# A change to a kernel

A Trainium2 kernel in Tile for eight cores. Each change is traced through the code before it is run; then its result is given, and at the end why.

## The inputs

From the reference program:

~~~python
kernel_name = 'mk_sandwich_d1_jaxref_r4_2019e7'
~~~

The reference program's inputs, by name, type and shape, before any split over the cores:

~~~text
L0_attn_x: bfloat16 [4, 1024, 512]
L0_attn_w_qkv: bfloat16 [1536, 512]
L0_attn_b_qkv: bfloat16 [1536]
L0_attn_w_out: bfloat16 [512, 512]
L0_attn_b_out: bfloat16 [512]
L0_ffn_router_weight: bfloat16 [8, 512]
L0_ffn_gate_up_proj: bfloat16 [8, 704, 512]
L0_ffn_down_proj: bfloat16 [8, 512, 352]
L0_ffn_sh_gate_w: bfloat16 [1408, 512]
L0_ffn_sh_up_w: bfloat16 [1408, 512]
L0_ffn_sh_down_w: bfloat16 [512, 1408]
L0_ffn_shared_gate_w: bfloat16 [1, 512]
~~~

## The kernel

This version passes the check below. Parts that the changes do not touch are left out, as marked.

~~~python
import math
import ml_dtypes
import numpy as np
from concourse import bass, mybir
from concourse.libnrt import PhysicalAddress, get_dma_mask_from_physical, logical_to_physical_core_id
ALL = ("core_a", "core_b", "hbm")
BF = mybir.dt.bfloat16
HF = mybir.dt.float16
F32 = mybir.dt.float32
U32 = mybir.dt.uint32
I32 = mybir.dt.int32
ACT = mybir.ActivationFunctionType
ALU = mybir.AluOpType
AX = mybir.AxisListType
RG = [list(range(8))]
EPS = 1e-5
NT = 15
ROW = 514
FAR = 1 << 20
def input_shard_spec():
    return {
        "L0_attn_x": (("core_a", "core_b"), "hbm", None),
        "L0_ffn_gate_up_proj": (ALL, None, None),
        "L0_ffn_down_proj": (ALL, None, None),
        "L0_ffn_sh_gate_w": (ALL, None),
        "L0_ffn_sh_up_w": (ALL, None),
        "L0_ffn_sh_down_w": (ALL, None),
    }
def _consts():
# ... lines 30 to 35 left out
    mask = np.zeros((128, 4, 4, 128))
# ... lines 37 to 50 left out
    ones_h = np.ones((128, 128), hf)
    hfc = np.concatenate(
        [ident_h, qdec.reshape(128, 512).astype(hf), upper, ones_h, mask.reshape(128, 2048).astype(hf)], axis=1
    )
    bfc = np.eye(128).astype(ml_dtypes.bfloat16)
    odd = np.zeros((128, 8))
    odd[:, 1::2] = 1.0
    iota8 = np.tile(np.arange(8.0), (128, 1))
    e = np.arange(8)
    tri = np.tile(((e[None, :] < e[:, None]) * 1.0).reshape(1, 64), (128, 1))
    thr = np.tile(np.arange(4) * 128.0, (128, 1))
    jv = np.tile(np.arange(16.0), (128, 1))
    fc = np.concatenate([lamn.reshape(128, 512), kdec, odd, iota8, tri, thr, jv], axis=1).astype(np.float32)
    pair = (np.arange(2)[None, :, None] * 512 + np.arange(4)[None, None, :] * 128 + np.arange(128)[:, None, None])
    pair = pair.reshape(128, 8).astype(np.uint32)
    init = np.zeros((128, ROW // 2), np.uint32)
    init[:, ROW // 2 - 1] = FAR
    return hfc, bfc, fc, pair, init
def kernel(tc, ins, outs):
    nc = tc.nc
    PE = mybir.EngineType.PE
# ... lines 72 to 79 left out
    hS = nc.dram_tensor("hS", [NT * 128, ROW], HF)
    yD = nc.dram_tensor("yD", [1024, 512], BF)
# ... lines 82 to 85 left out
    ):
        att_cm = tc.sbuf_pool(name="att", bufs=1)
        att = att_cm.__enter__()
        pid = nc.vector.partition_id()
        def psum(shape, dt, name):
            return ps.tile(shape, dt, tag="ps", name=name)
        def psum2(shape, dt, name):
            return ps.tile(shape, dt, tag="sc", name=name)
        order = tc.manual_schedule()
        order.__enter__()
        xs = per.tile([128, 4, 512], BF, name="xs")
        xv = x[:, :, :].rearrange("a (t p) h -> p (a t) h", p=128)
        nc.sync.dma_start(out=xs[:, 0:2], in_=xv[:, 0:2])
        nc.sync.dma_start(out=xs[:, 2:4], in_=xv[:, 2:4])
        hfc = per.tile([128, 2944], HF, name="hfc_s")
        nc.sync.dma_start(out=hfc[:, 0:128], in_=hfc_d[:, 0:128])
        b12 = att.tile([12, 128], BF, name="b12")
        nc.scalar.dma_start(out=b12[:], in_=ins["L0_attn_b_qkv"][:].rearrange("(a b) -> a b", a=12))
        bfc = per.tile([128, 128], BF, name="bfc_s")
        nc.scalar.dma_start(out=bfc[:], in_=bfc_d[:, :])
        wqkv = per.tile([128, 4, 1536], BF, tag="wqkv", name="wqkv")
# ... lines 107 to 109 left out
        vbias = att.tile([128, 512], BF, name="vbias")
        nc.sync.dma_start(out=vbias[:], in_=ins["L0_attn_b_qkv"][1024:1536].unsqueeze(0).broadcast_to([128, 512]))
        fc = per.tile([128, 512 + 16 + 8 + 8 + 64 + 4 + 16], F32, name="fc_s")
        nc.sync.dma_start(out=fc[:], in_=fc_d[:, :])
        nc.sync.dma_start(out=hfc[:, 128:2944], in_=hfc_d[:, 128:2944])
        m_gu = att.tile([128, 4, 2, 176], BF, name="m_gu")
        nc.sync.dma_start_transpose(out=m_gu[:, :, 0, :], in_=ins["L0_ffn_sh_gate_w"][:, :])
        nc.sync.dma_start_transpose(out=m_gu[:, :, 1, :], in_=ins["L0_ffn_sh_up_w"][:, :])
        m_egu = att.tile([128, 4, 704], BF, name="m_egu")
        nc.sync.dma_start_transpose(out=m_egu[:], in_=ins["L0_ffn_gate_up_proj"][0, :, :])
        m_sd = per.tile([128, 11, 64], BF, name="m_sd")
        nc.sync.dma_start_transpose(out=m_sd[:], in_=ins["L0_ffn_sh_down_w"][:, :])
        wout = att.tile([128, 4, 512], BF, name="wout")
        nc.sync.dma_start_transpose(out=wout[:], in_=ins["L0_attn_w_out"][:, :])
        ednat = att.tile([128, 4, 352], BF, name="ednat")
# ... lines 125 to 127 left out
        rwn = att.tile([9, 512], BF, name="rwn")
        nc.sync.dma_start(out=rwn[0:8, :], in_=ins["L0_ffn_router_weight"][:, :])
        nc.sync.dma_start(out=rwn[8:9, :], in_=ins["L0_ffn_shared_gate_w"][:, :])
        obias = att.tile([1, 512], BF, name="obias")
        nc.sync.dma_start(out=obias[:], in_=ins["L0_attn_b_out"][:].rearrange("(a b) -> a b", a=1))
        pairt = per.tile([128, 8], U32, name="pairt")
        nc.sync.dma_start(out=pairt[:], in_=pair_d[:, :])
        initt = att.tile([128, ROW // 2], U32, name="initt")
        nc.sync.dma_start(out=initt[:], in_=init_d[:, :])
        ident = hfc[:, 0:128]
        qdec = hfc[:, 128:640].rearrange("p (g c) -> p g c", g=4)
        upper = hfc[:, 640:768]
        ones_h = hfc[:, 768:896]
        mask = hfc[:, 896:2944].rearrange("p (a b) -> p a b", a=4)
# ... lines 142 to 145 left out
        tri = fc[:, 544:608].rearrange("p (a b) -> p a b", a=8)
        thr = fc[:, 608:612]
        jv = fc[:, 612:628]
        neghalf = per.tile([128, 4], F32, name="neghalf")
        nc.gpsimd.memset(neghalf[:], -0.5)
        ones = per.tile([1, 128], BF, name="ones")
        nc.gpsimd.memset(ones[:], 1.0)
        bd = att.tile([128, 4, 4, 128], HF, name="bd")
        nc.gpsimd.memset(bd[:], 0.0)
        sloc = att.tile([128, 5, 128], F32, name="sloc")
        nc.gpsimd.memset(sloc[:, 0, :], 0.0)
        nc.scalar.activation(neghalf[:, 3:4], neghalf[:, 0:1], ACT.Copy)
        warm = psum([128, 512], F32, "warm")
        for _ in range(10):
            nc.tensor.matmul(warm[:], bd[:, 0, 0, :], bd[:, 0].rearrange("p g f -> p (g f)"), start=True, stop=True)
        a_gu = per.tile([128, 8, 8, 176], BF, name="a_gu")
        a_egu = per.tile([128, 8, 4, 704], BF, name="a_egu")
        a_ed = per.tile([128, 8, 3, 512], BF, name="a_ed")
        a_st = per.tile([128, 8, 128], HF, name="a_st")
        m_ed = att.tile([128, 3, 512], BF, name="m_ed")
        m_st = per.tile([128, 128], HF, name="m_st")
        def rstd_of(var, rstd, k):
            ve = wk.tile([128, k], F32, tag=f"ve{k}", name="ve")
            nc.vector.tensor_scalar_add(ve[:], var, EPS)
            nc.gpsimd.tensor_tensor(out=rstd, in0=ve[:], in1=neghalf[:, 0:k], op=ALU.pow)
        def stats(src, mv):
            st = wk.tile([128, 6], F32, tag="st", name="st", bufs=4)
            nc.vector.bn_stats(out=st[:], in_=src)
            nc.vector.bn_aggr(out=mv, in_=st[:])
        u = per.tile([128, 4, 512], F32, name="u")
        sh2 = per.tile([128, 4], F32, name="sh2")
        hT = per.tile([128, 4, 512], HF, name="hT")
        rw_s = per.tile([128, 4, 16], BF, name="rw_s")
        sig = per.tile([128, 4], F32, name="sig")
        w12 = per.tile([128, 2, 4], F32, name="w12")
        posu = per.tile([128, 2, 4], U32, name="posu")
        ej = per.tile([1, 16], I32, name="ej")
        if True:
            zk = att.tile([128, 2 * 4 * ROW], HF, tag="zk", name="zk")
            zT = zk[:, 0:2048].rearrange("p (a b) -> p a b", a=4)
            kd = zk[:, 2048:4096].rearrange("p (a b) -> p a b", a=4)
            mv1 = att.tile([128, 4, 2], F32, name="mv1")
            rs1 = att.tile([128, 4], F32, name="rs1")
            zs = []
            def znorm(t):
                z = wk.tile([128, 512], HF, tag="z", name="z", bufs=4)
                nc.vector.tensor_scalar(
                    out=z[:], in0=xs[:, t, :], scalar1=mv1[:, t, 0:1], scalar2=rs1[:, t : t + 1],
                    op0=ALU.subtract, op1=ALU.mult,
                )
                zs.append(z)
# ... lines 197 to 210 left out
            sems = cc.sems
            def bcast(k, dst, src, pattern, cc=cc, sems=sems):
                inc = cc.remote_dma_broadcast_einops(dst, src, remote_sem=sems[k], repeat=pattern)
                cc.wait_inc(sems[k], inc, acquire=[dst])
            bt = psum2([128, 12], BF, "bt")
            nc.tensor.transpose(bt[:], b12[:], bfc[0:12, 0:12])
            bcol = att.tile([128, 12], F32, name="bcol")
            nc.scalar.copy(bcol[:], bt[:])
            for t in range(4):
                tp = psum([128, 4, 128], HF, "tp")
                for hc in range(4):
                    nc.tensor.transpose(tp[:, hc, :], zs[t][:, hc * 128 : hc * 128 + 128], ident)
                nc.scalar.copy(zT[:, :, t * 128 : t * 128 + 128], tp[:])
            qT = att.tile([128, 4, 512], HF, name="qT")
            qdT = att.tile([128, 4, 512], HF, name="qdT")
            kT = att.tile([128, 4, 512], HF, name="kT")
            vv = att.tile([128, 4, 512], HF, name="vv")
            for g in range(4):
                pk = psum2([128, 512], F32, "pk")
                for hc in range(4):
                    nc.tensor.matmul(
                        pk[:], wqkv[:, hc, 512 + g * 128 : 640 + g * 128], zT[:, hc, :], start=hc == 0, stop=hc == 3
                    )
                nc.scalar.activation(kT[:, g, :], pk[:], ACT.Identity, bias=bcol[:, 4 + g : 5 + g])
            def vproj(t):
                pv = psum([128, 512], F32, "pv")
                for hc in range(4):
                    nc.tensor.matmul(
                        pv[:], zT[:, hc, t * 128 : t * 128 + 128], wqkv[:, hc, 1024:1536], start=hc == 0, stop=hc == 3
                    )
                nc.vector.tensor_tensor(out=vv[:, t, :], in0=pv[:], in1=vbias[:], op=ALU.add)
            def kdecay(n):
                tk = psum2([128, 16, 32], HF, "tk")
                for g in range(4):
                    nc.tensor.transpose(
                        tk[:, 4 * g : 4 * g + 4, :].rearrange("p a b -> p (a b)"), kT[:, g, n * 128 : n * 128 + 128], ident
                    )
                nc.vector.tensor_tensor(
                    out=kd[:, n, :].rearrange("p (h d) -> p h d", h=16),
                    in0=tk[:],
                    in1=kdec.unsqueeze(2).broadcast_to([128, 16, 32]),
                    op=ALU.mult,
                )
            def qproj(g):
                pq = psum([128, 512], F32, "pq")
                for hc in range(4):
                    nc.tensor.matmul(
                        pq[:], wqkv[:, hc, g * 128 : g * 128 + 128], zT[:, hc, :], start=hc == 0, stop=hc == 3
                    )
                nc.scalar.activation(qT[:, g, :], pq[:], ACT.Identity, bias=bcol[:, g : g + 1])
            def qdecay(g):
                nc.vector.tensor_tensor(
                    out=qdT[:, g, :].rearrange("p (n c) -> p n c", n=4),
                    in0=qT[:, g, :].rearrange("p (n c) -> p n c", n=4),
                    in1=qdec[:, g : g + 1, :].broadcast_to([128, 4, 128]),
                    op=ALU.mult,
                )
# ... lines 268 to 283 left out
            for n in range(1, 4):
                tmp = wk.tile([128, 128], F32, tag="stmp", name="stmp")
# ... lines 286 to 290 left out
            par = att.tile([128, 1], F32, name="par")
# ... lines 292 to 298 left out
            mvo = att.tile([128, 4, 2], F32, name="mvo")
            r2 = att.tile([128, 4], F32, name="r2")
            mvu = att.tile([128, 4, 2], F32, name="mvu")
            r3 = att.tile([128, 4], F32, name="r3")
            sTms, oaccs, aTs, pos_ = {}, {}, {}, {}
            def scores(n):
                cs = slice(n * 128, n * 128 + 128)
                sTm = sTms[n] = att.tile([128, 4, 512], HF, tag="sTm", name="sTm", bufs=2)
                sc = [psum2([128, 4, 128], F32, f"sc{j}") for j in range(4)]
                for j in range(4):
                    rw = slice(32 * j, 32 * j + 32)
                    for g in range(4):
                        nc.tensor.matmul(sc[j][:, g, :], kT[rw, g, cs], qT[rw, g, cs], start=True, stop=True)
                for j in range(4):
                    src = sc[j][:].rearrange("p g c -> p (g c)")
                    if j:
                        raw = att.tile([128, 512], HF, tag="raw", name="raw", bufs=2)
                        nc.scalar.copy(raw[:], src)
                        nc.vector.tensor_tensor(out=sTm[:, j, :], in0=raw[:], in1=mask[:, j, :], op=ALU.mult)
                    else:
                        nc.vector.tensor_tensor(out=sTm[:, j, :], in0=src, in1=mask[:, j, :], op=ALU.mult)
            def intra(n):
                oacc = oaccs[n] = psum([128, 4, 128], F32, "oacc")
                for j in range(4):
                    for g in range(4):
                        h = 4 * g + j
                        nc.tensor.matmul(
                            oacc[32 * j : 32 * j + 32, g, :],
                            vv[:, n, h * 32 : h * 32 + 32],
                            sTms[n][:, j, g * 128 : g * 128 + 128],
                            start=g == 0, stop=False, skip_group_check=True,
                        )
            def states():
                carry = att.tile([128, 4, 128], F32, name="carry")
                nc.vector.scalar_tensor_tensor(
                    out=carry[:],
                    in0=a_st[:, bass.ds(pid & 6, 1), :].broadcast_to([128, 4, 128]),
                    scalar=par[:],
                    in1=lamn.rearrange("p (n f) -> p n f", n=4),
                    op0=ALU.mult, op1=ALU.mult,
                )
                nc.vector.tensor_add(carry[:], carry[:], sloc[:, 0:4])
                for j in range(4):
                    rw = slice(32 * j, 32 * j + 32)
                    dst = bd[rw].rearrange("p n g f -> p (n g) f")[:, :, 32 * j : 32 * j + 32]
                    src = carry[rw].rearrange("p n (g d) -> p (n g) d", g=4)
                    if j % 2:
                        nc.vector.tensor_copy(dst, src)
                    else:
                        nc.scalar.copy(dst, src)
            def inter(n):
                cs = slice(n * 128, n * 128 + 128)
                for g in range(4):
                    nc.tensor.matmul(
                        oaccs[n][:, g, :], bd[:, n, g, :], qdT[:, g, cs], start=False, stop=g == 3, skip_group_check=True
                    )
                aT = aTs[n] = att.tile([128, 4, 128], HF, tag="aT", name="aT", bufs=2)
                nc.scalar.copy(aT[:], oaccs[n][:])
            def proj(t):
                po = pos_[t] = psum([128, 512], F32, "po")
                nc.tensor.matmul(po[:], ones[:], obias[:], start=True, stop=False)
                for g in range(4):
                    nc.tensor.matmul(po[:], aTs[t][:, g, :], wout[:, g, :], start=False, stop=g == 3)
                stats(po[:], mvo[:, t, :])
                rstd_of(mvo[:, t, 1:2], r2[:, t : t + 1], 1)
            def resid(t):
                nc.vector.scalar_tensor_tensor(
                    out=u[:, t, :], in0=pos_[t][:], scalar=r2[:, t : t + 1], in1=xs[:, t, :], op0=ALU.mult, op1=ALU.add
                )
                stats(u[:, t, :], mvu[:, t, :])
                rstd_of(mvu[:, t, 1:2], r3[:, t : t + 1], 1)
            nms = {}
            def norm(t):
                nm = wk.tile([128, 1], F32, tag="nm", name="nm")
                nc.vector.scalar_tensor_tensor(
                    out=nm[:], in0=mvu[:, t, 0:1], scalar=-1.0, in1=r3[:, t : t + 1], op0=ALU.mult, op1=ALU.mult
                )
                nc.scalar.activation(
                    hrow[:, 0, t, 0:512], u[:, t, :], ACT.Identity, bias=nm[:], scale=r3[:, t : t + 1]
                )
                nc.vector.scalar_tensor_tensor(
                    out=sh2[:, t : t + 1], in0=mvo[:, t, 0:1], scalar=-1.0, in1=r2[:, t : t + 1],
                    op0=ALU.mult, op1=ALU.mult,
                )
                nc.gpsimd.tensor_copy(hrow[:, 1, t, 0:512], hrow[:, 0, t, 0:512])
            def htrans(t):
                tp2 = psum([128, 4, 128], HF, "tp2")
                for hc in range(4):
                    nc.tensor.transpose(tp2[:, hc, :], hrow[:, 0, t, hc * 128 : hc * 128 + 128], ident)
                nc.scalar.copy(hT[:, :, t * 128 : t * 128 + 128], tp2[:])
            gv = a_gu[:].rearrange("p a r k -> p a (r k)")
            acts = []
            def shared_gu(half, lo, hi):
                if not acts:
                    acts.append(per.tile([128, 11, 512], BF, tag="wqkv", name="act"))
                act = acts[0]
                ts = slice(half * 256, half * 256 + 256)
                for b in range(lo, hi):
                    bs = slice(b * 128, b * 128 + 128)
                    pg = psum2([128, 256], F32, "pg")
                    pu = psum2([128, 256], F32, "pu")
                    for hc in range(4):
                        nc.tensor.matmul(pg[:], gv[:, 2 * hc, bs], hT[:, hc, ts], start=hc == 0, stop=hc == 3)
                    for hc in range(4):
                        nc.tensor.matmul(pu[:], gv[:, 2 * hc + 1, bs], hT[:, hc, ts], start=hc == 0, stop=hc == 3)
                    sg = wk.tile([128, 256], BF, tag="sg", name="sg", bufs=2)
                    nc.scalar.activation(sg[:], pg[:], ACT.Silu)
                    nc.vector.tensor_mul(act[:, b, ts], pu[:], sg[:])
            def own_down():
                for b, lo in enumerate((0, 128, 224)):
                    td = psum([128, 4, 128], BF, "td")
                    for a in range(4):
                        nc.tensor.transpose(td[:, a, :], ednat[:, a, lo : lo + 128], bfc[:])
                    nc.scalar.copy(m_ed[:, b, :], td[:].rearrange("p a b -> p (a b)"))
                nc.gpsimd.memset(m_ed[0:32, 2, :], 0.0)
                rT = psum([128, 4, 16], BF, "rT")
                for hc in range(4):
                    nc.tensor.transpose(rT[:, hc, 0:9], rwn[:, hc * 128 : hc * 128 + 128], bfc[0:9, 0:9])
                nc.scalar.copy(rw_s[:, :, 0:9], rT[:, :, 0:9])
            hrow_t = att.tile([128, 2 * 4 * ROW], HF, tag="zk", name="hrow")
            hrow = hrow_t[:].rearrange("p (k t r) -> p k t r", k=2, t=4)
            nc.gpsimd.tensor_copy(
                hrow.rearrange("p k t r -> p (k t) r")[:, :, 512:514].bitcast(U32), pairt[:].unsqueeze(2)
            )
            scores(0)
            own_down()
            scores(1)
            intra(0)
            states()
            nc.scalar.dma_start(
                out=hS[:, :].rearrange("(j p) r -> p j r", p=128),
                in_=initt[:].bitcast(HF).unsqueeze(1).broadcast_to([128, NT, ROW]),
            )
            scores(2)
            inter(0)
            intra(1)
            proj(0)
            inter(1)
            bcast(2, a_egu[:], m_egu[:], "R p a k -> S p R a k")
            bcast(3, a_ed[:], m_ed[:], "R p a k -> S p R a k")
            scores(3)
            resid(0)
            intra(2)
# ... lines 442 to 447 left out
            inter(3)
            norm(1)
            htrans(0)
            resid(2)
            proj(3)
            htrans(1)
            shared_gu(0, 0, 1)
            norm(2)
            resid(3)
            shared_gu(0, 1, 2)
            htrans(2)
            norm(3)
            shared_gu(0, 2, 4)
            htrans(3)
            order.__exit__(None, None, None)
            lg = psum([128, 4, 16], F32, "lg")
            for t in range(4):
                for hc in range(4):
                    nc.tensor.matmul(
                        lg[:, t, 0:9], hT[:, hc, t * 128 : t * 128 + 128], rw_s[:, hc, 0:9], start=hc == 0, stop=hc == 3
                    )
            ls = att.tile([128, 4, 16], F32, name="ls")
            nc.vector.tensor_copy(ls[:, :, 0:9], lg[:, :, 0:9])
            mx = att.tile([128, 4, 8], F32, name="mx")
            mi = att.tile([128, 4, 8], U32, name="mi")
# ... lines 473 to 475 left out
            mif = att.tile([128, 2, 4], F32, name="mif")
            nc.vector.tensor_copy(mif[:], mi[:, :, 0:2].rearrange("p t k -> p k t"))
            oh = att.tile([128, 2, 4, 8], F32, name="oh")
            nc.vector.tensor_tensor(
                out=oh[:].rearrange("p k t e -> p (k t) e"),
                in0=iota8.unsqueeze(1).broadcast_to([128, 8, 8]),
                in1=mif[:].rearrange("p k t -> p (k t)").unsqueeze(2).broadcast_to([128, 8, 8]),
                op=ALU.is_equal,
            )
            ms = att.tile([128, 4, 8], HF, name="ms")
            nc.vector.tensor_add(ms[:], oh[:, 0], oh[:, 1])
            shared_gu(0, 4, 8)
            rk = psum([128, 8, 8], F32, "rk")
            rkv = rk[:].rearrange("p a b -> p (a b)")
            msv = ms[:].rearrange("p a b -> p (a b)")
            nc.tensor.matmul(rkv[:, 0:32], upper, msv, start=True, stop=False, skip_group_check=True)
            for s in range(1, 4):
                nc.tensor.matmul(
                    rkv[:, 8 * s : 32], ones_h, msv[:, 0 : 32 - 8 * s], start=False, stop=s == 3, skip_group_check=True
                )
            tt = psum([128, 8], F32, "tt")
            for t in range(4):
                nc.tensor.matmul(tt[:], ones_h, ms[:, t, :], start=t == 0, stop=t == 3)
            cmp_ = att.tile([128, 8, 4], F32, name="cmp_")
            nc.vector.tensor_tensor(
                out=cmp_[:], in0=tt[:].unsqueeze(2).broadcast_to([128, 8, 4]),
                in1=thr.unsqueeze(1).broadcast_to([128, 8, 4]), op=ALU.is_gt,
            )
            ntl = att.tile([128, 8], F32, name="ntl")
            nc.vector.tensor_reduce(out=ntl[:], in_=cmp_[:], axis=AX.X, op=ALU.add)
            cs_ = att.tile([128, 8, 8], F32, name="cs_")
            nc.vector.tensor_tensor(out=cs_[:], in0=tri, in1=ntl[:].unsqueeze(1).broadcast_to([128, 8, 8]), op=ALU.mult)
            base = att.tile([128, 8], F32, name="base")
            nc.vector.tensor_reduce(out=base[:], in_=cs_[:], axis=AX.X, op=ALU.add)
            b128 = att.tile([128, 8], F32, name="b128")
            nc.vector.tensor_scalar_mul(b128[:], base[:], 128.0)
            slot = att.tile([128, 4, 8], F32, name="slot")
            nc.vector.tensor_tensor(
                out=slot[:], in0=rk[:, 0:4, :], in1=b128[:].unsqueeze(1).broadcast_to([128, 4, 8]), op=ALU.add
            )
            prod = att.tile([128, 2, 4, 8], F32, name="prod")
            for k in range(2):
                nc.vector.tensor_mul(prod[:, k], oh[:, k], slot[:])
            posf = att.tile([128, 8], F32, name="posf")
            nc.vector.tensor_reduce(
                out=posf[:], in_=prod[:].rearrange("p k t e -> p (k t) e"), axis=AX.X, op=ALU.add
            )
            nc.vector.tensor_copy(posu[:].rearrange("p k t -> p (k t)"), posf[:])
            scat = []
            for t in range(4):
                for k in range(2):
                    i = nc.gpsimd.indirect_dma_start(
                        out=hS[:, :],
                        out_offset=bass.IndirectOffsetOnAxis(ap=posu[:, k, t : t + 1], axis=0),
                        in_=hrow[:, k, t, :],
                        in_offset=None,
                    )
                    for p in scat:
                        tc.declare_no_dep(i.ins, p.ins, reason="slots are unique")
                    scat.append(i)
            shared_gu(0, 8, 11)
            ende = att.tile([1, 8], F32, name="ende")
            nc.vector.tensor_add(ende[:], base[0:1], ntl[0:1])
            ecmp = att.tile([1, 16, 8], F32, name="ecmp")
            nc.vector.tensor_tensor(
                out=ecmp[:], in0=ende[:].unsqueeze(1).broadcast_to([1, 16, 8]),
                in1=jv[0:1].unsqueeze(2).broadcast_to([1, 16, 8]), op=ALU.is_le,
            )
            ejf = att.tile([1, 16], F32, name="ejf")
            nc.vector.tensor_reduce(out=ejf[:], in_=ecmp[:], axis=AX.X, op=ALU.add)
            nc.vector.tensor_scalar_min(ej[:], ejf[:], 7.0)
            dm = att.tile([128, 4], F32, name="dm")
            nc.vector.tensor_sub(dm[:], mx[:, :, 0], mx[:, :, 1])
            th = att.tile([128, 8], F32, name="th")
            nc.scalar.activation(th[:, 0:4], dm[:], ACT.Tanh, scale=0.5)
            nc.scalar.activation(th[:, 4:8], ls[:, :, 8], ACT.Tanh, scale=0.5)
            nc.vector.tensor_scalar(out=w12[:, 0], in0=th[:, 0:4], scalar1=0.5, scalar2=0.5, op0=ALU.mult, op1=ALU.add)
            nc.vector.tensor_scalar(out=w12[:, 1], in0=th[:, 0:4], scalar1=-0.5, scalar2=0.5, op0=ALU.mult, op1=ALU.add)
            nc.vector.tensor_scalar(out=sig[:], in0=th[:, 4:8], scalar1=0.5, scalar2=0.5, op0=ALU.mult, op1=ALU.add)
            shared_gu(1, 0, 11)
        cc_cm.__exit__(None, None, None)
        att_cm.__exit__(None, None, None)
        ffn_cm = tc.sbuf_pool(name="ffn", bufs=1, reuse_waits="tile")
        ffn = ffn_cm.__enter__()
        a_sd = ffn.tile([128, 11, 8, 64], BF, name="a_sd")
        with tc.collective(replica_groups=RG, shared_outs=[a_sd[:]], sems=1) as cc:
            bcast(0, a_sd[:], m_sd[:], "R p a k -> S p a R k", cc, cc.sems)
            act = acts[0]
            dg = ffn.tile([128, 2, 4, 128], HF, name="dg")
            for k in range(2):
                for t in range(4):
                    nc.vector.tensor_scalar_mul(dg[:, k, t, :], ident, w12[:, k, t : t + 1])
            X = ffn.tile([128, NT, ROW], HF, name="X")
            hv = hS[:, :].rearrange("(j p) r -> p j r", p=128)
            for lo, hi in ((0, 2), (2, 5), (5, 10), (10, 15)):
                nc.sync.dma_start(out=X[:, lo:hi, :], in_=hv[:, lo:hi, :])
            _, evals = nc.values_load_multi_w_load_instructions(
                ej[0:1, 0:NT], engines=[PE], min_val=0, max_val=7,
                skip_runtime_bounds_check_because="ej counts experts and is clamped to 7",
            )
            XTs, pys = {}, {}
            def xtrans(j):
                xp = psum([128, 4, 128], HF, "xp")
                for hc in range(4):
                    nc.tensor.transpose(xp[:, hc, :], X[:, j, hc * 128 : hc * 128 + 128], ident)
                XT = XTs[j] = ffn.tile([128, 4, 128], HF, tag="XT", name="XT", bufs=3)
                nc.vector.tensor_copy(XT[:], xp[:])
            ats = {}
            def gate_up(j):
                e = evals[j]
                eg = psum2([128, 352], F32, "eg")
                eu = psum2([128, 352], F32, "eu")
                for hc in range(4):
                    nc.tensor.matmul(
                        eg[:], XTs[j][:, hc, :], a_egu[:, bass.ds(e, 1), hc, 0:352], start=hc == 0, stop=hc == 3
                    )
                for hc in range(4):
                    nc.tensor.matmul(
                        eu[:], XTs[j][:, hc, :], a_egu[:, bass.ds(e, 1), hc, 352:704], start=hc == 0, stop=hc == 3
                    )
                es = ffn.tile([128, 352], BF, tag="es", name="es", bufs=3)
                nc.scalar.activation(es[:], eg[:], ACT.Silu)
                at = ats[j] = ffn.tile([128, 352], BF, tag="at", name="at", bufs=3)
                nc.vector.tensor_mul(at[:], eu[:], es[:])
            yscat, aT2s = [], {}
            def atrans(j):
                ap_ = psum([128, 3, 128], BF, "ap_")
                for b, lo in enumerate((0, 128, 224)):
                    nc.tensor.transpose(ap_[:, b, :], ats[j][:, lo : lo + 128], bfc[:])
                aT2 = aT2s[j] = ffn.tile([128, 3, 128], BF, tag="aT2", name="aT2", bufs=3)
                nc.vector.tensor_copy(aT2[:], ap_[:])
            def down(j):
                e = evals[j]
                py = psum([128, 512], F32, "py")
                for b in range(3):
                    nc.tensor.matmul(py[:], aT2s[j][:, b, :], a_ed[:, bass.ds(e, 1), b, :], start=b == 0, stop=b == 2)
                ys = ffn.tile([128, 512], BF, tag="ys", name="ys", bufs=4)
                nc.scalar.copy(ys[:], py[:])
                i = nc.gpsimd.indirect_dma_start(
                    out=yD[:, :],
                    out_offset=bass.IndirectOffsetOnAxis(ap=X[:, j, 512:514].bitcast(U32), axis=0),
                    in_=ys[:],
                    in_offset=None,
                    bounds_check=1023,
                    oob_is_err=False,
                )
                for p in yscat:
                    tc.declare_no_dep(i.ins, p.ins, reason="pair rows are unique")
                yscat.append(i)
            xtrans(0)
            xtrans(1)
            for j in range(NT):
                gate_up(j)
                if j >= 1:
                    atrans(j - 1)
                if j + 2 < NT:
                    xtrans(j + 2)
                if j >= 2:
                    down(j - 2)
            atrans(NT - 1)
            down(NT - 2)
        a_out = a_egu[:].rearrange("p a b c -> p (a b c)")[:, 0:16384].rearrange("p (t r h) -> p t r h", t=4, r=8)
        with tc.collective(replica_groups=RG, shared_outs=[a_out], sems=4) as cc:
            sems = cc.sems
            Y = ffn.tile([128, 2, 4, 512], BF, name="Y")
            yv = yD[:, :].rearrange("(k t p) h -> p k t h", k=2, p=128)
            shs = {}
            def shared_down(t):
                pd = psum2([128, 512], F32, "pd")
                for b in range(11):
                    nc.tensor.matmul(
                        pd[:], act[:, b, t * 128 : t * 128 + 128], a_sd[:, b].rearrange("p r k -> p (r k)"),
                        start=b == 0, stop=b == 10,
                    )
                s_ = shs[t] = ffn.tile([128, 512], BF, tag="shs", name="s_", bufs=4)
                nc.scalar.activation(s_[:], pd[:], ACT.Identity, scale=sig[:, t : t + 1])
            ov = out[:, :, :].rearrange("b (s t p) h -> t p (b s) h", s=2, p=128)
            pfs, yos = {}, {}
            mv4 = ffn.tile([128, 4, 2], F32, name="mv4")
            r4 = ffn.tile([128, 4], F32, name="r4")
            def combine(t):
                pf = pfs[t] = psum([128, 512], F32, "pf")
                nc.tensor.matmul(pf[:], bfc[:], shs[t][:], start=True, stop=False)
                for k in range(2):
                    nc.tensor.matmul(pf[:], dg[:, k, t, :], Y[:, k, t, :], start=False, stop=k == 1)
                stats(pf[:], mv4[:, t, :])
                rstd_of(mv4[:, t, 1:2], r4[:, t : t + 1], 1)
            def emit(t):
                nb = wk.tile([128, 1], F32, tag="nm", name="nb")
                nc.vector.scalar_tensor_tensor(
                    out=nb[:], in0=mv4[:, t, 0:1], scalar=-1.0, in1=r4[:, t : t + 1], op0=ALU.mult, op1=ALU.mult
                )
                nc.vector.tensor_add(nb[:], nb[:], sh2[:, t : t + 1])
                fn = ffn.tile([128, 512], F32, tag="fn", name="fn", bufs=2)
                nc.scalar.activation(fn[:], pfs[t][:], ACT.Identity, bias=nb[:], scale=r4[:, t : t + 1])
                yo = wk.tile([128, 512], BF, tag="z", name="yo", bufs=4)
                nc.vector.tensor_add(yo[:], fn[:], u[:, t, :])
                for arm in tc.SwitchCoreId([mybir.EngineType.Pool, mybir.EngineType.SP]):
                    rank = arm.logical % 8
                    chip = [
                        logical_to_physical_core_id(arm.logical - rank + r, arm.node_id_4, trn_type="TRN2")
                        for r in range(8)
                    ]
                    pa = PhysicalAddress.from_phys(chip[0], node_id=arm.node_id_4)
                    cc.remote_dma(
                        a_out[:, t, rank], yo[:], remote_sem=sems[t], pid=pa.pnc, routing_id=pa.rid,
                        dma_engine_mask=get_dma_mask_from_physical(chip[rank], chip[0]),
                    )
                    if rank == 0:
                        inc = sum(get_dma_mask_from_physical(c, chip[0]).bit_count() for c in chip)
                        cc.wait_inc(sems[t], inc, acquire=[a_out[:, t]])
                        nc.sync.dma_start(out=ov[t], in_=a_out[:, t])
            shared_down(0)
            down(NT - 1)
            for t in range(4):
                nc.sync.dma_start(out=Y[:, :, t, :], in_=yv[:, :, t, :])
            shared_down(1)
            shared_down(2)
            combine(0)
            shared_down(3)
            combine(1)
            emit(0)
            combine(2)
            emit(1)
            combine(3)
            emit(2)
            emit(3)
        ffn_cm.__exit__(None, None, None)
~~~

## The check

Each version is built for the chip and then run in the instruction-level simulator with its race detector on. The run must end, and the outputs must be finite and agree with the reference within bounds. A version can fail by a data race, a semaphore race, a deadlock, NaN or inf, wrong values, a read of memory that it has not written, or a refusal by the build. The simulator fills memory that was never written with NaN and refuses most reads of bytes that still belong to an earlier tile. Tile gives a tile its slot at its first write; tiles of one tag take their slots in the order in which the code first writes them, while other ready work may be reordered; a deadlock over slots is found when the kernel is built. The race detector takes semaphore waits and drains, with what follows from them, as order. Queue order serves between TensorE's matmuls and transposes, except in the row-tile case below; on another engine it does not order a compute instruction's write after an earlier compute instruction's read, whatever the distance. It also counts as data races, when nothing orders them, two engines on one PSUM bank and 32-partition quadrant, reads included; two matmuls from different row tiles of one tiling mode into one bank and quadrant; and two Pool instructions in which different Q7 cores both read or both write the same 16 partitions, the cores being counted from each operand's start partition. A wait on an engine's compute instruction covers its earlier compute instructions. Most reads of SBUF or PSUM bytes last written under another tensor's name are refused, padding included.

## Change 1, to the kernel above

~~~diff
--- before.py
+++ after.py
@@ -57,9 +57,9 @@
     odd[:, 1::2] = 1.0
     iota8 = np.tile(np.arange(8.0), (128, 1))
     e = np.arange(8)
-    tri = np.tile(((e[None, :] < e[:, None]) * 1.0).reshape(1, 64), (128, 1))
+    tri = np.tile(((e[None, :] < e[:, None]) * 128.0).reshape(1, 64), (128, 1))
     thr = np.tile(np.arange(4) * 128.0, (128, 1))
-    jv = np.tile(np.arange(16.0), (128, 1))
+    jv = np.tile(np.arange(16.0) * 128.0, (128, 1))
     fc = np.concatenate([lamn.reshape(128, 512), kdec, odd, iota8, tri, thr, jv], axis=1).astype(np.float32)
     pair = (np.arange(2)[None, :, None] * 512 + np.arange(4)[None, None, :] * 128 + np.arange(128)[:, None, None])
     pair = pair.reshape(128, 8).astype(np.uint32)
@@ -95,7 +95,8 @@
         order.__enter__()
         xs = per.tile([128, 4, 512], BF, name="xs")
         xv = x[:, :, :].rearrange("a (t p) h -> p (a t) h", p=128)
-        nc.sync.dma_start(out=xs[:, 0:2], in_=xv[:, 0:2])
+        nc.sync.dma_start(out=xs[:, 0:1], in_=xv[:, 0:1])
+        nc.scalar.dma_start(out=xs[:, 1:2], in_=xv[:, 1:2])
         nc.sync.dma_start(out=xs[:, 2:4], in_=xv[:, 2:4])
         hfc = per.tile([128, 2944], HF, name="hfc_s")
         nc.sync.dma_start(out=hfc[:, 0:128], in_=hfc_d[:, 0:128])
@@ -154,7 +155,7 @@
         nc.gpsimd.memset(bd[:], 0.0)
         sloc = att.tile([128, 5, 128], F32, name="sloc")
         nc.gpsimd.memset(sloc[:, 0, :], 0.0)
-        nc.scalar.activation(neghalf[:, 3:4], neghalf[:, 0:1], ACT.Copy)
+        nc.scalar.activation(sloc[:, 4, 0:1], sloc[:, 0, 0:1], ACT.Silu)
         warm = psum([128, 512], F32, "warm")
         for _ in range(10):
             nc.tensor.matmul(warm[:], bd[:, 0, 0, :], bd[:, 0].rearrange("p g f -> p (g f)"), start=True, stop=True)
@@ -220,7 +221,10 @@
                 tp = psum([128, 4, 128], HF, "tp")
                 for hc in range(4):
                     nc.tensor.transpose(tp[:, hc, :], zs[t][:, hc * 128 : hc * 128 + 128], ident)
-                nc.scalar.copy(zT[:, :, t * 128 : t * 128 + 128], tp[:])
+                if t < 3:
+                    nc.scalar.copy(zT[:, :, t * 128 : t * 128 + 128], tp[:])
+                else:
+                    nc.vector.tensor_copy(zT[:, :, t * 128 : t * 128 + 128], tp[:])
             qT = att.tile([128, 4, 512], HF, name="qT")
             qdT = att.tile([128, 4, 512], HF, name="qdT")
             kT = att.tile([128, 4, 512], HF, name="kT")
@@ -304,22 +308,23 @@
             def scores(n):
                 cs = slice(n * 128, n * 128 + 128)
                 sTm = sTms[n] = att.tile([128, 4, 512], HF, tag="sTm", name="sTm", bufs=2)
-                sc = [psum2([128, 4, 128], F32, f"sc{j}") for j in range(4)]
-                for j in range(4):
+                sc = {j: psum2([128, 4, 128], F32, f"sc{j}") for j in (3, 1, 0, 2)}
+                for j in (3, 1, 0, 2):
                     rw = slice(32 * j, 32 * j + 32)
                     for g in range(4):
                         nc.tensor.matmul(sc[j][:, g, :], kT[rw, g, cs], qT[rw, g, cs], start=True, stop=True)
-                for j in range(4):
+                for j in (3, 1, 0, 2):
                     src = sc[j][:].rearrange("p g c -> p (g c)")
                     if j:
                         raw = att.tile([128, 512], HF, tag="raw", name="raw", bufs=2)
                         nc.scalar.copy(raw[:], src)
-                        nc.vector.tensor_tensor(out=sTm[:, j, :], in0=raw[:], in1=mask[:, j, :], op=ALU.mult)
+                        eng = nc.gpsimd if j == 3 else nc.vector
+                        eng.tensor_tensor(out=sTm[:, j, :], in0=raw[:], in1=mask[:, j, :], op=ALU.mult)
                     else:
                         nc.vector.tensor_tensor(out=sTm[:, j, :], in0=src, in1=mask[:, j, :], op=ALU.mult)
             def intra(n):
                 oacc = oaccs[n] = psum([128, 4, 128], F32, "oacc")
-                for j in range(4):
+                for j in (0, 1, 2, 3):
                     for g in range(4):
                         h = 4 * g + j
                         nc.tensor.matmul(
@@ -337,12 +342,13 @@
                     in1=lamn.rearrange("p (n f) -> p n f", n=4),
                     op0=ALU.mult, op1=ALU.mult,
                 )
-                nc.vector.tensor_add(carry[:], carry[:], sloc[:, 0:4])
+                tot = att.tile([128, 4, 128], HF, name="tot")
+                nc.vector.tensor_add(tot[:], carry[:], sloc[:, 0:4])
                 for j in range(4):
                     rw = slice(32 * j, 32 * j + 32)
                     dst = bd[rw].rearrange("p n g f -> p (n g) f")[:, :, 32 * j : 32 * j + 32]
-                    src = carry[rw].rearrange("p n (g d) -> p (n g) d", g=4)
-                    if j % 2:
+                    src = tot[rw].rearrange("p n (g d) -> p (n g) d", g=4)
+                    if j < 3:
                         nc.vector.tensor_copy(dst, src)
                     else:
                         nc.scalar.copy(dst, src)
@@ -421,21 +427,19 @@
                 hrow.rearrange("p k t r -> p (k t) r")[:, :, 512:514].bitcast(U32), pairt[:].unsqueeze(2)
             )
             scores(0)
-            own_down()
             scores(1)
             intra(0)
             states()
+            scores(2)
             nc.scalar.dma_start(
                 out=hS[:, :].rearrange("(j p) r -> p j r", p=128),
                 in_=initt[:].bitcast(HF).unsqueeze(1).broadcast_to([128, NT, ROW]),
             )
-            scores(2)
             inter(0)
             intra(1)
             proj(0)
             inter(1)
             bcast(2, a_egu[:], m_egu[:], "R p a k -> S p R a k")
-            bcast(3, a_ed[:], m_ed[:], "R p a k -> S p R a k")
             scores(3)
             resid(0)
             intra(2)
@@ -448,6 +452,8 @@
             inter(3)
             norm(1)
             htrans(0)
+            own_down()
+            bcast(3, a_ed[:], m_ed[:], "R p a k -> S p R a k")
             resid(2)
             proj(3)
             htrans(1)
@@ -457,9 +463,8 @@
             shared_gu(0, 1, 2)
             htrans(2)
             norm(3)
-            shared_gu(0, 2, 4)
+            shared_gu(0, 2, 3)
             htrans(3)
-            order.__exit__(None, None, None)
             lg = psum([128, 4, 16], F32, "lg")
             for t in range(4):
                 for hc in range(4):
@@ -484,18 +489,18 @@
             )
             ms = att.tile([128, 4, 8], HF, name="ms")
             nc.vector.tensor_add(ms[:], oh[:, 0], oh[:, 1])
-            shared_gu(0, 4, 8)
+            shared_gu(0, 3, 5)
             rk = psum([128, 8, 8], F32, "rk")
             rkv = rk[:].rearrange("p a b -> p (a b)")
             msv = ms[:].rearrange("p a b -> p (a b)")
+            tt = psum([128, 8], F32, "tt")
+            for t in range(4):
+                nc.tensor.matmul(tt[:], ones_h, ms[:, t, :], start=t == 0, stop=t == 3)
             nc.tensor.matmul(rkv[:, 0:32], upper, msv, start=True, stop=False, skip_group_check=True)
             for s in range(1, 4):
                 nc.tensor.matmul(
                     rkv[:, 8 * s : 32], ones_h, msv[:, 0 : 32 - 8 * s], start=False, stop=s == 3, skip_group_check=True
                 )
-            tt = psum([128, 8], F32, "tt")
-            for t in range(4):
-                nc.tensor.matmul(tt[:], ones_h, ms[:, t, :], start=t == 0, stop=t == 3)
             cmp_ = att.tile([128, 8, 4], F32, name="cmp_")
             nc.vector.tensor_tensor(
                 out=cmp_[:], in0=tt[:].unsqueeze(2).broadcast_to([128, 8, 4]),
@@ -507,20 +512,23 @@
             nc.vector.tensor_tensor(out=cs_[:], in0=tri, in1=ntl[:].unsqueeze(1).broadcast_to([128, 8, 8]), op=ALU.mult)
             base = att.tile([128, 8], F32, name="base")
             nc.vector.tensor_reduce(out=base[:], in_=cs_[:], axis=AX.X, op=ALU.add)
-            b128 = att.tile([128, 8], F32, name="b128")
-            nc.vector.tensor_scalar_mul(b128[:], base[:], 128.0)
             slot = att.tile([128, 4, 8], F32, name="slot")
             nc.vector.tensor_tensor(
-                out=slot[:], in0=rk[:, 0:4, :], in1=b128[:].unsqueeze(1).broadcast_to([128, 4, 8]), op=ALU.add
+                out=slot[:], in0=rk[:, 0:4, :], in1=base[:].unsqueeze(1).broadcast_to([128, 4, 8]), op=ALU.add
             )
             prod = att.tile([128, 2, 4, 8], F32, name="prod")
-            for k in range(2):
-                nc.vector.tensor_mul(prod[:, k], oh[:, k], slot[:])
+            nc.vector.tensor_tensor(
+                out=prod[:].rearrange("p k t e -> p k (t e)"),
+                in0=oh[:].rearrange("p k t e -> p k (t e)"),
+                in1=slot[:].rearrange("p t e -> p (t e)").unsqueeze(1).broadcast_to([128, 2, 32]),
+                op=ALU.mult,
+            )
             posf = att.tile([128, 8], F32, name="posf")
             nc.vector.tensor_reduce(
                 out=posf[:], in_=prod[:].rearrange("p k t e -> p (k t) e"), axis=AX.X, op=ALU.add
             )
             nc.vector.tensor_copy(posu[:].rearrange("p k t -> p (k t)"), posf[:])
+            order.__exit__(None, None, None)
             scat = []
             for t in range(4):
                 for k in range(2):
@@ -533,9 +541,11 @@
                     for p in scat:
                         tc.declare_no_dep(i.ins, p.ins, reason="slots are unique")
                     scat.append(i)
-            shared_gu(0, 8, 11)
+            shared_gu(0, 5, 11)
             ende = att.tile([1, 8], F32, name="ende")
-            nc.vector.tensor_add(ende[:], base[0:1], ntl[0:1])
+            nc.vector.scalar_tensor_tensor(
+                out=ende[:], in0=ntl[0:1], scalar=128.0, in1=base[0:1], op0=ALU.mult, op1=ALU.add
+            )
             ecmp = att.tile([1, 16, 8], F32, name="ecmp")
             nc.vector.tensor_tensor(
                 out=ecmp[:], in0=ende[:].unsqueeze(1).broadcast_to([1, 16, 8]),
@@ -552,34 +562,30 @@
             nc.vector.tensor_scalar(out=w12[:, 0], in0=th[:, 0:4], scalar1=0.5, scalar2=0.5, op0=ALU.mult, op1=ALU.add)
             nc.vector.tensor_scalar(out=w12[:, 1], in0=th[:, 0:4], scalar1=-0.5, scalar2=0.5, op0=ALU.mult, op1=ALU.add)
             nc.vector.tensor_scalar(out=sig[:], in0=th[:, 4:8], scalar1=0.5, scalar2=0.5, op0=ALU.mult, op1=ALU.add)
-            shared_gu(1, 0, 11)
+            shared_gu(1, 0, 9)
         cc_cm.__exit__(None, None, None)
         att_cm.__exit__(None, None, None)
         ffn_cm = tc.sbuf_pool(name="ffn", bufs=1, reuse_waits="tile")
         ffn = ffn_cm.__enter__()
         a_sd = ffn.tile([128, 11, 8, 64], BF, name="a_sd")
-        with tc.collective(replica_groups=RG, shared_outs=[a_sd[:]], sems=1) as cc:
-            bcast(0, a_sd[:], m_sd[:], "R p a k -> S p a R k", cc, cc.sems)
+        if True:
             act = acts[0]
             dg = ffn.tile([128, 2, 4, 128], HF, name="dg")
             for k in range(2):
                 for t in range(4):
                     nc.vector.tensor_scalar_mul(dg[:, k, t, :], ident, w12[:, k, t : t + 1])
-            X = ffn.tile([128, NT, ROW], HF, name="X")
-            hv = hS[:, :].rearrange("(j p) r -> p j r", p=128)
-            for lo, hi in ((0, 2), (2, 5), (5, 10), (10, 15)):
-                nc.sync.dma_start(out=X[:, lo:hi, :], in_=hv[:, lo:hi, :])
+            XT = ffn.tile([128, 4, NT * 128], HF, name="XT")
+            ids = ffn.tile([128, NT, 2], HF, name="ids")
+            tick = ffn.tile([1, 4], HF, name="tick")
+            for q, (lo, hi) in enumerate(((0, 256), (256, 640), (640, 1280), (1280, 1920))):
+                nc.sync.dma_start_transpose(out=XT[:, :, lo:hi], in_=hS[lo:hi, 0:512])
+                nc.vector.tensor_copy(tick[:, q : q + 1], XT[0:1, 0, lo : lo + 1])
+                if q == 0:
+                    nc.scalar.dma_start(out=ids[:], in_=hS[:, 512:514].rearrange("(j p) r -> p j r", p=128))
             _, evals = nc.values_load_multi_w_load_instructions(
                 ej[0:1, 0:NT], engines=[PE], min_val=0, max_val=7,
                 skip_runtime_bounds_check_because="ej counts experts and is clamped to 7",
             )
-            XTs, pys = {}, {}
-            def xtrans(j):
-                xp = psum([128, 4, 128], HF, "xp")
-                for hc in range(4):
-                    nc.tensor.transpose(xp[:, hc, :], X[:, j, hc * 128 : hc * 128 + 128], ident)
-                XT = XTs[j] = ffn.tile([128, 4, 128], HF, tag="XT", name="XT", bufs=3)
-                nc.vector.tensor_copy(XT[:], xp[:])
             ats = {}
             def gate_up(j):
                 e = evals[j]
@@ -587,11 +593,11 @@
                 eu = psum2([128, 352], F32, "eu")
                 for hc in range(4):
                     nc.tensor.matmul(
-                        eg[:], XTs[j][:, hc, :], a_egu[:, bass.ds(e, 1), hc, 0:352], start=hc == 0, stop=hc == 3
-                    )
-                for hc in range(4):
-                    nc.tensor.matmul(
-                        eu[:], XTs[j][:, hc, :], a_egu[:, bass.ds(e, 1), hc, 352:704], start=hc == 0, stop=hc == 3
+                        eg[:], XT[:, hc, j * 128 : j * 128 + 128], a_egu[:, bass.ds(e, 1), hc, 0:352], start=hc == 0, stop=hc == 3
+                    )
+                for hc in range(4):
+                    nc.tensor.matmul(
+                        eu[:], XT[:, hc, j * 128 : j * 128 + 128], a_egu[:, bass.ds(e, 1), hc, 352:704], start=hc == 0, stop=hc == 3
                     )
                 es = ffn.tile([128, 352], BF, tag="es", name="es", bufs=3)
                 nc.scalar.activation(es[:], eg[:], ACT.Silu)
@@ -613,7 +619,7 @@
                 nc.scalar.copy(ys[:], py[:])
                 i = nc.gpsimd.indirect_dma_start(
                     out=yD[:, :],
-                    out_offset=bass.IndirectOffsetOnAxis(ap=X[:, j, 512:514].bitcast(U32), axis=0),
+                    out_offset=bass.IndirectOffsetOnAxis(ap=ids[:, j, :].bitcast(U32), axis=0),
                     in_=ys[:],
                     in_offset=None,
                     bounds_check=1023,
@@ -622,14 +628,15 @@
                 for p in yscat:
                     tc.declare_no_dep(i.ins, p.ins, reason="pair rows are unique")
                 yscat.append(i)
-            xtrans(0)
-            xtrans(1)
             for j in range(NT):
                 gate_up(j)
+                if j == 0:
+                    cc2 = tc.collective(replica_groups=RG, shared_outs=[a_sd[:], tick[:]], sems=1)
+                    cc = cc2.__enter__()
+                    bcast(0, a_sd[:], m_sd[:], "R p a k -> S p a R k", cc, cc.sems)
+                    cc2.__exit__(None, None, None)
                 if j >= 1:
                     atrans(j - 1)
-                if j + 2 < NT:
-                    xtrans(j + 2)
                 if j >= 2:
                     down(j - 2)
             atrans(NT - 1)
@@ -668,36 +675,40 @@
                 nc.vector.tensor_add(nb[:], nb[:], sh2[:, t : t + 1])
                 fn = ffn.tile([128, 512], F32, tag="fn", name="fn", bufs=2)
                 nc.scalar.activation(fn[:], pfs[t][:], ACT.Identity, bias=nb[:], scale=r4[:, t : t + 1])
-                yo = wk.tile([128, 512], BF, tag="z", name="yo", bufs=4)
-                nc.vector.tensor_add(yo[:], fn[:], u[:, t, :])
+                nc.vector.tensor_add(a_out[:, t, 0], fn[:], u[:, t, :])
                 for arm in tc.SwitchCoreId([mybir.EngineType.Pool, mybir.EngineType.SP]):
                     rank = arm.logical % 8
                     chip = [
                         logical_to_physical_core_id(arm.logical - rank + r, arm.node_id_4, trn_type="TRN2")
                         for r in range(8)
                     ]
-                    pa = PhysicalAddress.from_phys(chip[0], node_id=arm.node_id_4)
-                    cc.remote_dma(
-                        a_out[:, t, rank], yo[:], remote_sem=sems[t], pid=pa.pnc, routing_id=pa.rid,
-                        dma_engine_mask=get_dma_mask_from_physical(chip[rank], chip[0]),
-                    )
-                    if rank == 0:
-                        inc = sum(get_dma_mask_from_physical(c, chip[0]).bit_count() for c in chip)
-                        cc.wait_inc(sems[t], inc, acquire=[a_out[:, t]])
+                    if rank:
+                        pa = PhysicalAddress.from_phys(chip[0], node_id=arm.node_id_4)
+                        cc.remote_dma(
+                            a_out[:, t, rank], a_out[:, t, 0], remote_sem=sems[t], pid=pa.pnc, routing_id=pa.rid,
+                            dma_engine_mask=get_dma_mask_from_physical(chip[rank], chip[0]),
+                        )
+                    else:
+                        if t == 0:
+                            cc.wait_entry_barrier(synchronizes=[a_out[:, :, 1:8]])
+                        inc = sum(get_dma_mask_from_physical(c, chip[0]).bit_count() for c in chip[1:])
+                        cc.wait_inc(sems[t], inc, acquire=[a_out[:, t, 1:8]])
                         nc.sync.dma_start(out=ov[t], in_=a_out[:, t])
-            shared_down(0)
             down(NT - 1)
             for t in range(4):
                 nc.sync.dma_start(out=Y[:, :, t, :], in_=yv[:, :, t, :])
-            shared_down(1)
-            shared_down(2)
-            combine(0)
-            shared_down(3)
-            combine(1)
-            emit(0)
-            combine(2)
-            emit(1)
-            combine(3)
-            emit(2)
-            emit(3)
+            with tc.manual_schedule(engines={PE, mybir.EngineType.Activation, mybir.EngineType.DVE}):
+                shared_gu(1, 9, 11)
+                shared_down(0)
+                shared_down(1)
+                combine(0)
+                shared_down(2)
+                combine(1)
+                emit(0)
+                shared_down(3)
+                combine(2)
+                emit(1)
+                combine(3)
+                emit(2)
+                emit(3)
         ffn_cm.__exit__(None, None, None)
~~~

### Trace

1. The hunks in order.
   - `_consts`: `tri` and `jv` are scaled by 128.
   - `xs` loads as three DMAs, one of them on `nc.scalar`.
   - The warm activation becomes Silu, from `sloc[:, 0, 0:1]` into `sloc[:, 4, 0:1]`.
   - The `zT` copy for t = 3 goes to VectorE.
   - `scores` visits j as 3, 1, 0, 2, and the j = 3 mask product moves to GpSimd.
   - `states` adds into a new fp16 tile `tot`; three of the four copies run on VectorE.
   - `own_down` and `bcast(3, ...)` move after `htrans(0)`; the `hS` fill moves after `scores(2)`.
   - `order.__exit__` moves down to just after the write of `posu`.
   - `tt` is written before `rk`; `b128` goes away; `prod` becomes one instruction.
   - The `shared_gu` ranges change.
   - `X` and `xtrans` give way to `XT` (DMA transposes), `ids` and `tick`; the `a_sd` collective moves after `gate_up(0)`.
   - `emit` writes `a_out[:, t, 0]`, ranks 1 to 7 send, and rank 0 waits on an entry barrier. The tail runs under a manual schedule.

2. Routing arithmetic. Does every user of `base` expect slots rather than tiles? `cs_` is `tri * ntl`, so `base` is 128 times the preceding tile count. With ntl = 2, 1, 2, base is 0, 256, 384. `slot` adds `base` directly, as `b128` did. `ende` is `ntl*128 + base` = 256, 384, 640, compared with `jv` = 0, 128, ..., so `ecmp` agrees with the unscaled form (256 <= 256 as 2 <= 2). All values are exact in fp32. `prod` broadcasts the 32 (t e) values over k, giving the same products. The arithmetic is the same.

3. `sloc` and `xs`. The Silu reads row 0 after its memset. Row 4's later writer is in omitted lines; Tile orders that write after the activation. `neghalf` is now wholly -0.5 from the memset. The two slices `0:1` and `1:2` cover the old `0:2`.

4. `scores`. Are GpSimd's operands legal? `raw`, `mask` and `sTm` are all SBUF and start at partition 0, so each Q7 core keeps its own 16 partitions; PSUM is read only by ACT, or by VectorE for j = 0. Within one call each row tile j writes its own `sc[j]` bank, so no two row tiles share one there. First writes are 3, 1, 0, 2, the order in which the dict is built. `raw` has two slots: j = 3 and j = 1 fill them, and j = 2 waits until one of the two products that read them has finished; those wait for their ACT copies and for the `sTm` slot. No cycle. `sTm` for n = 2 reuses slot 0, freed by `intra(0)`, issued earlier.

5. `states`. `tot` is written whole by `tensor_add(tot[:], carry[:], sloc[:, 0:4])` before the copies. The fp16 rounding now happens at the add rather than at the copy, once either way.

6. Space, because `tot` adds 1024 B. `per`: 45056 + 24576 + 22528 + 12288 + 8192 + 5888 + 4096 + 4096 + 2512 + 2048 + 1408 + small tiles = 133792. `att`: qT, qdT, kT and vv 16384; zk 8224; sTm 8192; m_egu 5632; wout 4096; bd 4096; m_ed 3072; m_gu 2816; ednat 2816; sloc 2560; raw, carry and aT 6144; tot 1024; the biases, rwn, initt, b12 and small tiles about 4550; routing tiles 2384; in all about 71990. `wk` is about 6300 if its default is two buffers. The sum is near 212100 against about 208 KiB. The margin is thin, and the pool declarations are omitted, so no refusal follows. `ffn` shrinks: X (15420) and three old XT buffers become 15360 + 60 + 8.

7. Moved `own_down`. Can its PSUM tiles stall in written order? At that point `po` of t = 2 is held until `resid(2)`, which is VectorE work. `own_down` puts nothing on VectorE, so the VectorE work of `resid(2)` that reads `po` does not wait for it. `td` and `rT` are released by ACT copies directly after them. `m_ed` is complete before `bcast(3, ...)`, and `rw_s` before `lg`. No cycle appears.

8. The longer manual order. `shared_gu(0, ...)` covers 0-1, 1-2, 2-3, 3-5, 5-11; half 1 covers 0-9 then 9-11, so all 11 blocks of both halves are written before `shared_down(0)`. Half 0 needs only `htrans(0)` and `htrans(1)`, which precede it. `tt` is allocated and written before `rk`'s first matmul; both are read afterwards. The late blocks use `gv`, `hT`, `act` and `sg` from pools still open.

9. `XT`. Does the transpose match the old layout? Input `hS[lo:hi, 0:512]` gives `XT[p, hc, row]` = hS[row, hc*128 + p], the old transposes' mapping, and the convention of `m_egu`. Trips are rows 0-256, 256-640, 640-1280 and 1280-1920; byte offsets 0, 512, 1280 and 2560 and the 3840 B row are multiples of 32, the row counts are multiples of 16, and the dtype is fp16. All meet the limits the Trainium skill gives under "DMA: Bandwidth & Descriptors". On a 1028 B source pitch the Trainium skill does not say. Every `hS` row is filled from `initt`, so unused slots give zeros. `gate_up` reads columns 0-128 for j = 0, 896-1024 for j = 7, 1792-1920 for j = 14, all written. `ids` is [128, 15, 2] fp16, and each pair is one aligned u32 as before.

10. Transposes beside remote writes. The same skill warns of a hang when the two overlap. All transposes are on `nc.sync`, so one stream. `tick[:, q : q + 1]` is copied from each finished quarter, and `shared_outs=[a_sd[:], tick[:]]` makes a core's readiness for `a_sd` follow its four transposes. Tile also serializes transposes against a core's own sends. An incoming `a_ed` piece touches other bytes and is no data race. The tick copies depend only on transposes, so the collective cannot be waiting on itself.

11. `emit`. Who owns `a_out[:, t, 0]`? VectorE writes it on each core; peers write only `a_out[:, t, rank]` with rank 1 to 7, on rank 0. The bytes are disjoint, and `a_out` is a view of `a_egu`, so the name is unchanged. The VectorE write follows the `gate_up` reads by Tile's tracking, which in turn follow the arrival of `a_egu`. Rank 0 no longer sends, so its barrier wait would have vanished; `cc.wait_entry_barrier(synchronizes=[a_out[:, :, 1:8]])` supplies it. `inc` sums the masks of `chip[1:]`, exactly the seven senders, one semaphore per t. The output DMA reads slot 0 after the VectorE write and slots 1 to 7 after `wait_inc`.

12. Tail order. PE runs `shared_gu`, two `shared_down`, `combine(0)`, and so on; `combine` needs `Y`, which needs `down(NT - 1)`, issued before the block. `emit(0)` follows `combine(1)`, so two or three `pf` banks are live. Rank 0 waits for peers that need from it only its entry signal and what it broadcast earlier, so no ring closes.

13. Weighing. No fault is established. The thin space margin, the transpose from a 1028 B pitch and the entry-barrier handling are the remaining risks. The riskiest new access is the local write of `a_out[:, t, 0]` inside a shared output; the restriction of remote writes to ranks 1 to 7 closes it. The forecast is that the version passes.

Verdict before the run: it passes the check (chance of passing: 72 in 100).

### Result

The version passed the check.

## Why change 1 passed

A near version read memory that it had not written, or went out of bounds:

~~~text
concourse.bass_interp.WorkerFailure: Worker process crashed during simulation: 2 (exit code 1), 3 (exit code 1), 4 (exit code 1), 5 (exit code 1)
Worker 2 raised RuntimeError: Attempt to read data for sbuf tensor act_780 (id: 105) accessed memory that's potentially conflicting with
- wqkv_120 (line 107, id: 10)
(The other workers' errors are in this exception's `raised`, and on stderr.)
~~~

From that version to this one:

~~~diff
--- before.py
+++ after.py
@@ -542,5 +542,5 @@
                         tc.declare_no_dep(i.ins, p.ins, reason="slots are unique")
                     scat.append(i)
-            shared_gu(0, 5, 8)
+            shared_gu(0, 5, 11)
             ende = att.tile([1, 8], F32, name="ende")
             nc.vector.scalar_tensor_tensor(
~~~

Every block of `act` must be written before `shared_down` reads it. `act` is `[128, 11, 512]` BF, 11264 bytes per partition, with `tag="wqkv"`, so it takes the slot that held `wqkv` (12288 bytes). Any block not written still holds the projection weights under another tensor's name.

`shared_down(t)` loops `for b in range(11)` over `act[:, b, t * 128 : t * 128 + 128]`. For half 0 the calls cover 0-1, 1-2, 2-3, 3-5 and 5-11; for half 1, 0-9 and 9-11. `shared_gu(0, 5, 11)` closes the half-0 list and comes before the tail's first `shared_down(0)`. The half-1 remainder, `shared_gu(1, 9, 11)`, stands first in the manual schedule.

The near version differs only in `shared_gu(0, 5, 8)`. Blocks 8, 9 and 10 are then never written for tokens 0 to 255, so `shared_down(0)` and `shared_down(1)` would read them. The message names the read tensor as `act_780` and the conflicting one as `wqkv_120`; it does not name the instruction, but the `shared_down` matmuls are the only printed reads of `act`. The rule is the stated check: most reads of bytes last written under another tensor's name are refused. The shared tag comes from the code.

The trace in hindsight. Step 8 decided it: it added up the block ranges of both halves and found all 11 covered before `shared_down(0)`, though without noting that `act` shares the `wqkv` slot.

Step 12's "two or three `pf` banks are live" holds. In the written order each `emit` but the last follows one later `combine`, so two are live; a third is possible where PE starts a `combine` before ACT has finished an earlier `emit`, if the pool has the slot.

The byte sums of step 6 recount correctly. Steps 3, 6 and 7 rest partly on left-out lines: the later `sloc` writer, the pool declarations, and where t = 2 is projected. Steps 10 and 11 infer how the collective orders readiness and why the entry barrier is needed. The pass settles the space margin, since the build placed the tiles, and for the checker the 1028-byte source pitch and the barrier; for the chip it settles nothing about the last two.

To carry over. When a change splits or moves the partial-range calls that fill a tile reusing another tensor's slot, add up the ranges per half and confirm that each block the reader loops over is written before the first read.
